# A change to a kernel

A Trainium2 kernel in Tile for eight cores. Each change is traced through the code before it is run; then its result is given, and at the end why.

## The inputs

From the reference program:

~~~python
kernel_name = 'mk_xattn_ffn_d1_seqx_r2_866993'
~~~

The reference program's inputs, by name, type and shape, before any split over the cores:

~~~text
x: bfloat16 [8, 512, 512]
ctx_1024: bfloat16 [8, 77, 512]
L0_xattn_Wq: bfloat16 [512, 512]
L0_xattn_bq: bfloat16 [512]
L0_xattn_Wk: bfloat16 [512, 512]
L0_xattn_bk: bfloat16 [512]
L0_xattn_Wv: bfloat16 [512, 512]
L0_xattn_bv: bfloat16 [512]
L0_ffn_W_qkv: bfloat16 [512, 1536]
L0_ffn_b_qkv: bfloat16 [1536]
L0_ffn_W_gate: bfloat16 [512, 8]
L0_ffn_b_gate: bfloat16 [8]
L0_ffn_W_experts: bfloat16 [8, 512, 512]
L0_ffn_b_experts: bfloat16 [8, 512]
~~~

## The kernel

This version passes the check below. Parts that the changes do not touch are left out, as marked.

~~~python
import concourse.bass as bass
from concourse import mybir
from concourse.libnrt import (
    PhysicalAddress,
    get_dma_mask_from_physical,
    logical_to_physical_core_id,
)
from concourse.masks import make_identity
BF = mybir.dt.bfloat16
F32 = mybir.dt.float32
ACT = mybir.ActivationFunctionType
OP = mybir.AluOpType
AX = mybir.AxisListType
ENG = mybir.EngineType
GROUP = [list(range(8))]
CORES = ("core_a", "core_b", "hbm")
# ... lines 17 to 23 stand in the diff
    mx = wk.tile([128, 1], F32, name="fmx", bufs=1)
    pr = wk.tile([128, S], BF, name="fpr", bufs=1)
    pT = wk.tile([128, 4, 128], BF, name="fpT", bufs=1)
    ri = wk.tile([128, 1], F32, name="fri", bufs=1)
    with tc.For_i(0, 4, 1) as qt, tc.For_i(0, 4, 1) as g:
        for j in range(4):
            sc = psum.tile([128, S], F32, name="fsc", tag="sc")
            tp = psum.tile([128, 4, 128], BF, name="ftp", tag="po0")
            po = psum.tile([128, 33], F32, name="fpo", tag="po1")
            nc.vector.tensor_scalar(qm[:], q2T[:, bass.ds(g, 1), bass.ds(qt * 128, 128)].squeeze(1), blk[:, j : j + 1], None, OP.mult)
            nc.tensor.matmul(sc[:], qm[:], k2T[:, bass.ds(g, 1), :].squeeze(1), start=True, stop=True)
            nc.vector.tensor_reduce(mx[:], sc[:], axis=AX.X, op=OP.max)
            nc.vector.tensor_scalar(mx[:], mx[:], -scale, None, OP.mult)
            nc.scalar.activation(pr[:], sc[:], ACT.Exp, bias=mx[:], scale=scale)
            for kt in range(4):
                nc.tensor.transpose(tp[:, kt, :], pr[:, kt * 128 : (kt + 1) * 128], ident[:])
            nc.vector.tensor_copy(pT[:], tp[:])
            for kt in range(4):
                nc.tensor.matmul(
                    po[:], pT[:, kt, :], vaug[:, kt, bass.ds(g * 4 + j, 1), :].squeeze(1), start=(kt == 0), stop=(kt == 3)
                )
            nc.vector.reciprocal(ri[:], po[:, 32:33])
            nc.vector.tensor_scalar(
                att[:, bass.ds(qt, 1), bass.ds(g * 128 + j * 32, 32)].squeeze(1), po[:, 0:32], ri[:], None, OP.mult
            )
def kernel(tc, ins, outs):
    nc = tc.nc
    out = outs[0]
    x_d = ins["x"][0]
    ext_d = ins["ctx_1024"][0]
    def wt(ap):
        return ap.rearrange("(t p) f -> p t f", p=128)
    with (
        tc.sbuf_pool(name="const", bufs=1) as cst,
        tc.sbuf_pool(name="wts", bufs=1) as wp,
        tc.sbuf_pool(name="act", bufs=1) as ap_,
        tc.sbuf_pool(name="work", bufs=2) as wk,
        tc.sbuf_pool(name="es", bufs=3) as esp,
# ... lines 62 to 71 stand in the diff
        wg = wp.tile([128, 4, NE], BF, name="wg")
        we = wp.tile([128, NE, 4, D], BF, name="we")
        rows = wp.tile([12, 128], BF, name="rows")
        bvb = cst.tile([128, D], BF, name="bvb")
        bv2b = cst.tile([128, D], BF, name="bv2b")
        bgb = cst.tile([128, NE], BF, name="bgb")
# ... lines 78 to 89 stand in the diff
        wqkv_d = wt(ins["L0_ffn_W_qkv"][:, :])
        for j in (2, 1, 0):
            nc.sync.dma_start(out=wqkv[:, :, j * D : (j + 1) * D], in_=wqkv_d[:, :, j * D : (j + 1) * D])
        nc.sync.dma_start(out=bv2b[:], in_=ins["L0_ffn_b_qkv"][2 * D : 3 * D].partition_broadcast(128))
        nc.sync.dma_start(out=bex[:], in_=ins["L0_ffn_b_experts"][:, :])
        for e in range(NE):
            nc.sync.dma_start(out=we[:, e], in_=wt(ins["L0_ffn_W_experts"][e]))
        zt = cst.tile([128, S], BF, name="zt")
        nc.vector.memset(zt[:], 0.0)
        negh = cst.tile([128, 4], F32, name="negh")
        nc.vector.memset(negh[:], -0.5)
        iota8 = cst.tile([128, NE], F32, name="iota8")
        nc.gpsimd.iota(iota8[:], pattern=[[1, NE]], base=0, channel_multiplier=0, allow_small_or_imprecise_dtypes=True)
        blk = cst.tile([128, 4], F32, name="blk")
        nc.gpsimd.memset(blk[:], 1.0)
        nc.gpsimd.affine_select(
            out=blk[:], in_=blk[:], pattern=[[-32, 4]], base=0, channel_multiplier=1, compare_op=OP.is_ge, fill=0.0
        )
        nc.gpsimd.affine_select(
            out=blk[:], in_=blk[:], pattern=[[32, 4]], base=31, channel_multiplier=-1, compare_op=OP.is_ge, fill=0.0
# ... lines 110 to 115 stand in the diff
        xb = ap_.tile([128, 4, D], BF, name="xb", tag="xb")
        x1 = ap_.tile([128, 4, D], BF, name="x1")
        h = ap_.tile([128, 4, D], BF, name="h", tag="h")
        hT = ap_.tile([128, 4, S], BF, name="hT")
        h2 = ap_.tile([128, 4, D], BF, name="h2")
        h2T = ap_.tile([128, 4, S], BF, name="h2T")
        x1b = ap_.tile([128, 4, D], BF, name="x1b", tag="xb")
# ... lines 123 to 129 stand in the diff
        with tc.manual_schedule(engines={ENG.PE, ENG.Activation, ENG.DVE, ENG.Pool}):
            with tc.psum_pool(name="psA", bufs=1) as psA:
                def tpt():
# ... lines 133 to 152 stand in the diff
                def rstd(q):
                    nc.gpsimd.tensor_tensor(rs[:, q], sd[:, q], negh[:, q], OP.pow)
                def norm(t):
                    nc.vector.tensor_scalar(
# ... lines 157 to 162 stand in the diff
                    tp = tpt()
                    for c in range(4):
                        nc.tensor.transpose(tp[:, c, :], src[:, t, c * 128 : (c + 1) * 128], ident[:])
                    if dve:
# ... lines 167 to 287 stand in the diff
                for t in range(4):
                    nc.gpsimd.tensor_tensor(xb[:, t, :], x[:, t, :], bvb[:], OP.add)
                def x1_mm(t):
                    px = mmt()
                    nc.tensor.matmul(px[:], dg[:, t, :], vtok[:, t, :], start=True, stop=False)
                    nc.tensor.matmul(px[:], eT[:, t, :], vext[:], start=False, stop=True)
                    return px
                def x1_ev(t, px):
                    nc.vector.scalar_tensor_tensor(
                        x1[:, t, :], px[:], rr[:, t : t + 1], xb[:, t, :], OP.mult, OP.add,
                        accum_out=xs[:, t : t + 1],
                    )
                def x1_stat(t):
                    nc.vector.tensor_scalar(xs[:, t : t + 1], xs[:, t : t + 1], -1.0 / D, None, OP.mult)
                    jk = wk.tile([128, D], BF, name="jk")
                    nc.scalar.activation(
                        jk[:], x1[:, t, :], ACT.Square, bias=xs[:, t : t + 1], accum_out=sq[:, t : t + 1]
                    )
                def x1_var(t):
                    nc.vector.tensor_scalar(sd[:, t : t + 1], sq[:, t : t + 1], 1.0 / D, EPS, OP.mult, OP.add)
                def x1_norm(t):
                    nc.vector.tensor_scalar(
                        h2[:, t, :], x1[:, t, :], xs[:, t : t + 1], rs[:, t : t + 1], OP.add, OP.mult
                    )
                def x1_bn(t):
                    nc.vector.bn_stats(st[:, t, :], x1[:, t, :])
                def x1_bn_norm(t):
                    nc.vector.tensor_scalar(
                        h2[:, t, :], x1[:, t, :], mv[:, t, 0:1], rs[:, t : t + 1], OP.subtract, OP.mult
                    )
                def gate_mm(i):
                    pg = psA.tile([128, 2, NE], F32, name="pg", tag="ss", bufs=2)
# ... lines 320 to 326 left out
                def gate_ev(i, pg):
                    nc.vector.tensor_tensor(
                        lg[:, 2 * i : 2 * i + 2, :], pg[:], bgb[:].unsqueeze(1).to_broadcast([128, 2, NE]), OP.add
                    )
                def v_ops(pool, t, eng):
                    cell = {}
                    def mm(a):
                        if a == 0:
                            cell["pv"] = pool.tile(
                                [128, D], F32, name="pv2", tag="mm" if pool is psA else "pm", bufs=4 if pool is psA else 2
                            )
                        nc.tensor.matmul(
                            cell["pv"][:], h2T[:, a, t * 128 : (t + 1) * 128], wqkv[:, a, 2 * D :],
                            start=(a == 0), stop=(a == 3),
                        )
                        if a == 3:
                            src = cell["pv"][:].rearrange("p (h d) -> p h d", d=32)
                            if eng is nc.scalar:
                                eng.copy(vaug[:, t, :, 0:32], src)
                            else:
                                eng.tensor_copy(vaug[:, t, :, 0:32], src)
                    return [(lambda a=a: mm(a)) for a in range(4)]
                mq = wk.tile([128, 2, 4], F32, name="mq", bufs=1)
                def qk_ops(pool, c, j, lo=0, hi=S):
                    cell = {}
                    def mm(a):
                        if a == 0:
                            cell["pq"] = pool.tile(
                                [128, S], F32, name="pq2", tag="mm" if pool is psA else "pm", bufs=4 if pool is psA else 2
                            )
                        pq = cell["pq"]
                        nc.tensor.matmul(
                            pq[:, lo:hi], wqkv[:, a, j * D + c * 128 : j * D + (c + 1) * 128], h2T[:, a, lo:hi],
                            start=(a == 0), stop=(a == 3),
                        )
                        if a == 3 and pool is not psA:
                            qk_ev(c, j, pq, lo, hi)
                    return cell, [(lambda a=a: mm(a)) for a in range(4)]
                def qk_ev_act(c, j, pq, lo, hi):
                    nc.scalar.activation(
                        (q2T, k2T)[j][:, c, lo:hi], pq[:, lo:hi], ACT.Identity, bias=bT[:, 4 + 4 * j + c : 5 + 4 * j + c]
                    )
                def qk_ev(c, j, pq, lo, hi):
                    nc.vector.tensor_scalar(
                        (q2T, k2T)[j][:, c, lo:hi], pq[:, lo:hi], bT[:, 4 + 4 * j + c : 5 + 4 * j + c], None, OP.add
                    )
                def qk_abs(c, j):
                    nc.vector.tensor_reduce(
                        mq[:, j, c : c + 1], (q2T, k2T)[j][:, c, :], axis=AX.X, op=OP.max, apply_absolute_value=True
                    )
                pe_ = mmt()
# ... lines 378 to 436 stand in the diff
                    cell, fs = qk_ops(psA, 0, j, 256, 512)
                    for f in fs:
                        f()
                    qk_ev(0, j, cell["pq"], 256, 512)
                gate_ev(0, pg0)
                gate_ev(1, pg1)
                for t in range(4):
                    nc.gpsimd.tensor_tensor(x1b[:, t, :], x1[:, t, :], bv2b[:], OP.add)
            m8 = wk.tile([128, 4, NE], F32, name="m8", bufs=1)
            i8 = wk.tile([128, 4, NE], mybir.dt.uint32, name="i8", bufs=1)
            i8f = wk.tile([128, 4, 2], F32, name="i8f", bufs=1)
            ge = wk.tile([128, 4, NE], F32, name="ge", bufs=1)
            gs = wk.tile([128, 4], F32, name="gs", bufs=1)
            k0 = wk.tile([128, 4, NE], F32, name="k0", bufs=1)
            k1 = wk.tile([128, 4, NE], F32, name="k1", bufs=1)
            comb = wk.tile([128, 4, NE], BF, name="comb", bufs=1)
            for t in range(4):
                nc.vector.max(m8[:, t, :], lg[:, t, :])
            nc.vector.tensor_tensor(ge[:], lg[:], m8[:, :, 0:1].to_broadcast([128, 4, NE]), OP.subtract)
# ... lines 456 to 458 left out
            iob = iota8[:].unsqueeze(1).to_broadcast([128, 4, NE])
            nc.vector.tensor_tensor(k0[:], iob, i8f[:, :, 0:1].to_broadcast([128, 4, NE]), OP.is_equal)
            nc.vector.tensor_tensor(k1[:], iob, i8f[:, :, 1:2].to_broadcast([128, 4, NE]), OP.is_equal)
            nc.vector.tensor_tensor(k0[:], k0[:], k1[:], OP.add)
            def gate_exp():
                nc.scalar.activation(ge[:], ge[:], ACT.Exp)
            def gate_comb():
                nc.vector.tensor_reduce(gs[:], ge[:], axis=AX.X, op=OP.add)
                nc.vector.reciprocal(gs[:], gs[:])
                nc.vector.tensor_tensor(k0[:], k0[:], ge[:], OP.mult)
                nc.vector.tensor_tensor(comb[:], k0[:], gs[:].unsqueeze(2).to_broadcast([128, 4, NE]), OP.mult)
            def gate_rest(pool):
                tp = pool.tile([128, 4, 128], BF, name="ctp", tag="pm", bufs=2)
                for t in range(4):
                    nc.tensor.transpose(tp[:NE, t, :], comb[:, t, :], ident[:])
                nc.vector.tensor_copy(cT[:], tp[:NE])
                cdram = nc.dram_tensor("cdram", [NE, S], BF)
                nc.sync.dma_start(out=cdram[:, :], in_=cT[:].rearrange("e t s -> e (t s)"))
                nc.sync.dma_start(
                    out=cb[:],
                    in_=cdram[:, :].rearrange("e s -> (e s)").partition_broadcast(128).rearrange("p (e s) -> p e s", e=NE),
                )
            def hs_ev(e):
                nc.vector.tensor_tensor(hs[:, e], h2T[:], cb[:, e, :].unsqueeze(1).to_broadcast([128, 4, S]), OP.mult)
            recv = [ap_.tile([128, 8, D], BF, name=f"recv{t}") for t in range(4)]
            stage = [ap_.tile([128, D], BF, name=f"stage{t}") for t in range(4)]
            scale = 1.0 / (32.0**0.5)
            with tc.psum_pool(name="psB", bufs=1, reuse_waits="tile") as psB:
                state = {"pm": {}}
                def moe_pm(t):
                    if t not in state["pm"]:
                        state["pm"][t] = psB.tile([128, D], F32, name="pm", tag="pm", bufs=2)
                    return state["pm"][t]
                def moe_ops(t, lo=0, hi=D):
                    def bias():
                        nc.tensor.matmul(moe_pm(t)[:, lo:hi], cT[:, t, :], bex[:, lo:hi], start=True, stop=False)
                    def mm(e, a):
                        nc.tensor.matmul(
                            moe_pm(t)[:, lo:hi], hs[:, e, a, t * 128 : (t + 1) * 128], we[:, e, a, lo:hi],
                            start=False, stop=(e == NE - 1 and a == 3),
                        )
                    return [bias] + [(lambda e=e, a=a: mm(e, a)) for e in range(NE) for a in range(4)]
# ... lines 501 to 509 stand in the diff
                        f()
                    done[0] = min(len(fill), done[0] + n)
                def guard(pb_ap):
                    mp = wk.tile([128, 4], F32, name="mp", bufs=1)
                    mp4 = wk.tile([128, 4, 4], F32, name="mp4", bufs=1)
                    nc.vector.tensor_tensor(mp[:], mq[:, 0, :], mq[:, 1, :], OP.mult)
                    nc.vector.tensor_tensor(
                        mp4[:], mp[:].unsqueeze(2).to_broadcast([128, 4, 4]),
                        blk[:].unsqueeze(1).to_broadcast([128, 4, 4]), OP.mult,
                    )
                    pb = pb_ap
                    nc.tensor.matmul(
                        pb, ones[:], mp4[:].rearrange("p a b -> p (a b)"), start=False, stop=True, skip_group_check=True
                    )
                    fl = wk.tile([1, 1], F32, name="fl", bufs=1)
                    nc.vector.tensor_reduce(fl[:], pb, axis=AX.X, op=OP.max)
                    nc.vector.tensor_scalar(flag[:], fl[:], BOUND / scale, None, OP.is_le)
# ... lines 527 to 535 stand in the diff
                            nc.tensor.matmul(
                                po[qt // 2][:, qt % 2, j, :], es[:, j, qt * 128 : (qt + 1) * 128],
                                vaug[:, kt, 4 * g + j, :],
                                start=(kt == 0 and j == 0 and qt % 2 == 0), stop=(kt == 3), skip_group_check=True,
                            )
                def po_ev(g, po):
                    for i in range(2):
                        ri = wk.tile([128, 2, 4], F32, name="ri")
                        nc.vector.reciprocal(ri[:], po[i][:, :, :, 32])
                        nc.vector.tensor_tensor(
                            att[:, 2 * i : 2 * i + 2, g * 128 : (g + 1) * 128].rearrange("p u (j d) -> p u j d", d=32),
                            po[i][:, :, :, 0:32], ri[:].unsqueeze(3).to_broadcast([128, 2, 4, 32]), OP.mult,
                        )
                for r, (g, kt) in enumerate(units):
                    sc = psB.tile([128, 4, S], F32, name="sc", tag="sc")
                    es = esp.tile([128, 4, S], BF, name="es")
# ... lines 552 to 556 left out
                    for u in range(2):
                        nc.scalar.activation(
                            es[:, 2 * u : 2 * u + 2, :], sc[:, 2 * u : 2 * u + 2, :], ACT.Exp, scale=scale
                        )
                    if r == 0:
                        gate_exp()
                    if pend:
                        av(*pend, 2, 4)
                        if pend[1] == 3:
                            po_ev(pend[0], pend[3])
# ... lines 567 to 579 stand in the diff
                    if r == 14:
                        guard(pot[1][0:1, 264:280])
                    av(g, kt, es, po, 0, 2)
                    pend = (g, kt, es, po)
                av(*pend, 2, 4)
# ... lines 585 to 591 stand in the diff
                            dst = logical_to_physical_core_id(arm.logical - me, arm.node_id_4, trn_type="TRN2")
                            if me:
                                pa = PhysicalAddress.from_phys(dst, node_id=arm.node_id_4)
                                cc.remote_dma(
                                    recv[t][:, me, lo:hi], stage[t][:, lo:hi], remote_sem=cc.sems[i], pid=pa.pnc,
                                    routing_id=pa.rid, dma_engine_mask=get_dma_mask_from_physical(arm.pa.phys, dst),
                                )
                            else:
                                cc.wait_entry_barrier(synchronizes=[recv[t][:, :, lo:hi]])
# ... lines 601 to 606 left out
                                nc.sync.dma_start(out=rows_t[:, 0, :], in_=stage[t][:, lo:hi])
                                cc.wait_inc(cc.sems[i], n, acquire=[recv[t][:, :, lo:hi]])
                                nc.sync.dma_start(out=rows_t[:, 1:, :], in_=recv[t][:, 1:, lo:hi])
                    safe = nc.values_load(
                        flag[:], min_val=0, max_val=1,
                        skip_runtime_bounds_check_because="the flag is the result of a comparison",
# ... lines 613 to 627 stand in the diff
                                state["pm"].pop(3, None)
                                for f in moe_ops(3, lo, hi):
                                    f()
                                send(3 + k, 3, lo, hi)
~~~

## The check

Each version is built for the chip and then run in the instruction-level simulator with its race detector on. The run must end, and the outputs must be finite and agree with the reference within bounds. A version can fail by a data race, a semaphore race, a deadlock, NaN or inf, wrong values, a read of memory that it has not written, or a refusal by the build. The simulator fills memory that was never written with NaN and refuses most reads of bytes that still belong to an earlier tile. Tile gives a tile its slot at its first write; tiles of one tag take their slots in the order in which the code first writes them, while other ready work may be reordered; a deadlock over slots is found when the kernel is built.

## Change 1, to the kernel above

~~~diff
--- before.py
+++ after.py
@@ -17,7 +17,7 @@
 D, S, E, H, NE = 512, 512, 77, 16, 8
 EPS = 1e-5
 def input_shard_spec():
-    return {"x": (CORES, None, None), "ctx_1024": (CORES, None, None)}
+    return {"x": (CORES, None, None), "ctx_1024": (CORES, None, None), "L0_xattn_Wk": (CORES, None)}
 BOUND = 60.0
 def fallback(tc, nc, psum, wk, att, q2T, k2T, vaug, blk, ident, scale):
     qm = wk.tile([128, 128], BF, name="fqm", bufs=1)
@@ -62,10 +62,8 @@
     ):
         x = ap_.tile([128, 4, D], BF, name="x")
         xr = wt(x_d)
-        for t in range(4):
-            (nc.scalar if t == 1 else nc.sync).dma_start(out=x[:, t, :], in_=xr[:, t, :])
         wq = wp.tile([128, 4, D], BF, name="wq")
-        wkk = wp.tile([128, 4, D], BF, name="wkk")
+        wks = wp.tile([64, D], BF, name="wks")
         ext = wp.tile([E, D], BF, name="ext")
         wv = wp.tile([128, 4, D], BF, name="wv")
         wqkv = wp.tile([128, 4, 3 * D], BF, name="wqkv")
@@ -78,12 +76,16 @@
         bex = cst.tile([NE, D], BF, name="bex")
         ident = cst.tile([128, 128], BF, name="ident")
         make_identity(nc, ident[:])
-        nc.sync.dma_start(out=wq[:], in_=wt(ins["L0_xattn_Wq"][:, :]))
         nc.gpsimd.dma_start(out=rows[0:4, :], in_=ins["L0_xattn_bq"][:].rearrange("(a b) -> a b", b=128))
+        wq_d = wt(ins["L0_xattn_Wq"][:, :])
+        nc.sync.dma_start(out=wks[:], in_=ins["L0_xattn_Wk"][:, :])
+        for a in range(4):
+            (nc.scalar if a == 1 else nc.sync).dma_start(out=wq[:, a, :], in_=wq_d[:, a, :])
+        for t in range(4):
+            nc.sync.dma_start(out=x[:, t, :], in_=xr[:, t, :])
         nc.gpsimd.dma_start(out=rows[4:12, :], in_=ins["L0_ffn_b_qkv"][0 : 2 * D].rearrange("(a b) -> a b", b=128))
-        nc.sync.dma_start(out=wkk[:], in_=wt(ins["L0_xattn_Wk"][:, :]))
+        nc.sync.dma_start(out=wv[:], in_=wt(ins["L0_xattn_Wv"][:, :]))
         nc.sync.dma_start(out=ext[:], in_=ext_d)
-        nc.sync.dma_start(out=wv[:], in_=wt(ins["L0_xattn_Wv"][:, :]))
         nc.sync.dma_start(out=bvb[:], in_=ins["L0_xattn_bv"][:].partition_broadcast(128))
         nc.sync.dma_start(out=wg[:], in_=wt(ins["L0_ffn_W_gate"][:, :]))
         nc.sync.dma_start(out=bgb[:], in_=ins["L0_ffn_b_gate"][:].partition_broadcast(128))
@@ -110,6 +112,13 @@
         )
         ones = cst.tile([128, 1], F32, name="ones")
         nc.gpsimd.memset(ones[:], 1.0)
+        one1 = cst.tile([1, 1], BF, name="one1")
+        nc.gpsimd.memset(one1[:], 1.0)
+        mine = wp.tile([128, 5, 64], BF, name="mine")
+        nc.gpsimd.memset(mine[:, 4, :], 0.0)
+        every = wp.tile([128, 5, 8, 64], BF, name="every")
+        epst = cst.tile([128, 1], F32, name="epst")
+        nc.gpsimd.memset(epst[:], EPS)
         vaug = ap_.tile([128, 4, H, 33], BF, name="vaug")
         nc.gpsimd.memset(vaug[:, :, :, 32:33], 1.0)
         dmy = cst.tile([128, 1], F32, name="dmy")
@@ -123,7 +132,7 @@
         att = ap_.tile([128, 4, D], BF, name="att", tag="vtok")
         q2T = ap_.tile([128, 4, S], BF, name="q2T", tag="qT")
         k2T = ap_.tile([128, 4, S], BF, name="k2T", tag="h")
-        hs = ap_.tile([128, NE, 4, S], BF, name="hs")
+        hs = ap_.tile([128, NE, 4, S], BF, name="hs", tag="hs")
         cb = ap_.tile([128, NE, S], BF, name="cb")
         cT = wk.tile([NE, 4, 128], BF, name="cT", bufs=1)
         flag = wk.tile([1, 1], mybir.dt.int32, name="flag", bufs=1)
@@ -133,20 +142,21 @@
                     return psA.tile([128, 4, 128], BF, name="tp", tag="tp", bufs=2)
                 def mmt():
                     return psA.tile([128, S], F32, name="mm", tag="mm", bufs=4)
-                nc.scalar.activation(dmy[:], negh[:, 0:1], ACT.Exp)
-                wu = mmt()
-                for i in range(9):
-                    nc.tensor.matmul(wu[:], zt[:, :128], zt[:], start=True, stop=True)
+                nc.scalar.activation(dmy[:], epst[:], ACT.Sqrt)
                 st = wk.tile([128, 4, 6], F32, name="st", bufs=1)
                 mv = wk.tile([128, 4, 2], F32, name="mv", bufs=1)
                 sd = wk.tile([128, 4], F32, name="sd", bufs=1)
-                xm = wk.tile([128, 1], F32, name="xm", bufs=1)
                 rs = wk.tile([128, 4], F32, name="rs", bufs=1)
-                wkT = wp.tile([128, 4, D], BF, name="wkT")
                 extT = wp.tile([128, 4, E], BF, name="extT")
                 bT = cst.tile([128, 12], F32, name="bT")
+                bqT = cst.tile([128, 4], BF, name="bqT")
                 def bn(t):
                     nc.vector.bn_stats(st[:, t, :], x[:, t, :])
+                def agg1(t):
+                    nc.vector.bn_aggr(mv[:, t, :], st[:, t, :])
+                    nc.scalar.activation(sd[:, t : t + 1], mv[:, t, 1:2], ACT.Sqrt, bias=epst[:])
+                def rec(t):
+                    nc.vector.reciprocal(rs[:, t : t + 1], sd[:, t : t + 1])
                 def agg(t):
                     nc.vector.bn_aggr(mv[:, t, :], st[:, t, :])
                     nc.vector.tensor_scalar(sd[:, t : t + 1], mv[:, t, 1:2], EPS, None, OP.add)
@@ -157,6 +167,7 @@
                         h[:, t, :], x[:, t, :], mv[:, t, 0:1], rs[:, t : t + 1], OP.subtract, OP.mult
                     )
                 def warm(n):
+                    wu = mmt()
                     for _ in range(n):
                         nc.tensor.matmul(wu[:], zt[:, :128], zt[:], start=True, stop=True)
                 def transp(src, dstT, t, dve=False):
@@ -167,121 +178,130 @@
                         nc.vector.tensor_copy(dstT[:, :, t * 128 : (t + 1) * 128], tp[:])
                     else:
                         nc.scalar.copy(dstT[:, :, t * 128 : (t + 1) * 128], tp[:])
-                def wk_tr(hh):
+                warm(8)
+                wqT = ap_.tile([128, 4, D], BF, name="wqT", tag="vtok")
+                wkT = wp.tile([128, 4, 64], BF, name="wkT")
+                tp = tpt()
+                for hh in range(4):
+                    nc.tensor.transpose(tp[:, hh, :64], wks[:, hh * 128 : (hh + 1) * 128], ident[:64, :64])
+                nc.vector.tensor_copy(wkT[:], tp[:, :, :64])
+                for a in range(4):
+                    tp = tpt()
+                    for hh in range(4):
+                        nc.tensor.transpose(tp[:, hh, :], wq[:, a, hh * 128 : (hh + 1) * 128], ident[:])
+                    if a % 2 == 0:
+                        nc.vector.tensor_copy(wqT[:, :, a * 128 : (a + 1) * 128], tp[:])
+                    else:
+                        nc.scalar.copy(wqT[:, :, a * 128 : (a + 1) * 128], tp[:])
+                tpb = psA.tile([128, 12], BF, name="tpb", tag="ss", bufs=2)
+                nc.tensor.transpose(tpb[:, 0:4], rows[0:4, :], ident[:4, :4])
+                nc.vector.tensor_copy(bqT[:], tpb[:, 0:4])
+                pb_ = psA.tile([1, 64], F32, name="pb_", tag="ss", bufs=2)
+                for hh in range(4):
+                    nc.tensor.matmul(pb_[:], bqT[:, hh : hh + 1], wkT[:, hh, :], start=(hh == 0), stop=(hh == 3))
+                nc.vector.tensor_copy(mine[0:1, 4, :], pb_[:])
+                pm_ = psA.tile([128, 4, 64], F32, name="pm_", tag="mm", bufs=4)
+                for a in range(4):
+                    for hh in range(4):
+                        nc.tensor.matmul(
+                            pm_[:, a, :], wqT[:, hh, a * 128 : (a + 1) * 128], wkT[:, hh, :],
+                            start=(hh == 0), stop=(hh == 3),
+                        )
+                nc.scalar.copy(mine[:, 0:4, :], pm_[:])
+                vext = wk.tile([E, D], BF, name="vext", bufs=1)
+                vtok = ap_.tile([128, 4, D], BF, name="vtok", tag="vtok")
+                def v_tok(t, dve=False):
+                    pv = mmt()
+                    for a in range(4):
+                        nc.tensor.matmul(
+                            pv[:], hT[:, a, t * 128 : (t + 1) * 128], wv[:, a, :], start=(a == 0), stop=(a == 3)
+                        )
+                    (nc.vector.tensor_copy if dve else nc.scalar.copy)(vtok[:, t, :], pv[:])
+                with tc.collective(replica_groups=GROUP, shared_outs=[every[:]], sems=1) as cc0:
+                    cc0.remote_dma_broadcast_einops(every[:], mine[:], remote_sem=cc0.sems[0], repeat="R p a j -> S p a R j")
+                    bn(0)
+                    bn(1)
+                    agg1(0)
+                    agg1(1)
+                    bn(2)
+                    rec(0)
+                    norm(0)
+                    agg1(2)
+                    transp(h, hT, 0)
+                    bn(3)
+                    rec(1)
+                    norm(1)
+                    agg1(3)
+                    transp(h, hT, 1)
+                    rec(2)
+                    norm(2)
+                    nc.scalar.activation(dmy[:], sd[:, 3:4], ACT.Exp, scale=0.0)
+                    v_tok(0)
+                    transp(h, hT, 2, dve=True)
+                    rec(3)
+                    norm(3)
+                    transp(h, hT, 3, dve=True)
+                    v_tok(1)
                     tp = tpt()
                     for a in range(4):
-                        nc.tensor.transpose(tp[:, a, :], wkk[:, a, hh * 128 : (hh + 1) * 128], ident[:])
-                    nc.scalar.copy(wkT[:, hh, :], tp[:].rearrange("p a b -> p (a b)"))
-                bn(0)
-                jk = wk.tile([128, D], BF, name="jk")
-                nc.scalar.activation(jk[:], x[:, 1, :], ACT.Copy, accum_out=xm[:])
-                nc.scalar.activation(mv[:, 1, 0:1], xm[:], ACT.Copy, scale=1.0 / D)
-                nc.scalar.activation(xm[:], xm[:], ACT.Copy, scale=-1.0 / D)
-                jk = wk.tile([128, D], BF, name="jk")
-                nc.scalar.activation(jk[:], x[:, 1, :], ACT.Square, bias=xm[:], accum_out=mv[:, 1, 1:2])
-                nc.scalar.activation(sd[:, 1:2], mv[:, 1, 1:2], ACT.Copy, scale=1.0 / D, bias=EPS)
-                bn(2)
-                agg(0)
-                rstd(slice(0, 1))
-                bn(3)
-                agg(2)
-                rstd(slice(2, 3))
-                norm(0)
-                transp(h, hT, 0)
-                rstd(slice(1, 2))
-                agg(3)
-                rstd(slice(3, 4))
-                norm(2)
-                warm(1)
-                transp(h, hT, 2)
-                norm(1)
-                transp(h, hT, 1)
-                norm(3)
-                warm(1)
-                tpb = psA.tile([128, 12], BF, name="tpb", tag="ss", bufs=2)
-                nc.tensor.transpose(tpb[:], rows[:], ident[:12, :12])
-                transp(h, hT, 3, dve=True)
-                nc.vector.tensor_copy(bT[:], tpb[:])
-                kx = wk.tile([128, 4, E], BF, name="kx", bufs=1)
-                qT = ap_.tile([128, 4, S], BF, name="qT", tag="qT")
+                        nc.tensor.transpose(tp[:, a, :E], ext[:, a * 128 : (a + 1) * 128], ident[:E, :E])
+                    nc.vector.tensor_copy(extT[:], tp[:, :, :E])
+                    tpb2 = psA.tile([128, 12], BF, name="tpb2", tag="ss", bufs=2)
+                    nc.tensor.transpose(tpb2[:], rows[:], ident[:12, :12])
+                    nc.vector.tensor_copy(bT[:], tpb2[:])
+                    cc0.wait_inc(cc0.sems[0], 16, acquire=[every[:]])
+                pbt = psA.tile([128, 4], F32, name="pbt", tag="ss", bufs=2)
                 for c in range(4):
-                    pq = mmt()
+                    nc.tensor.matmul(
+                        pbt[:, c : c + 1], every[0:1, 4, 2 * c : 2 * c + 2, :].rearrange("p r j -> p (r j)"), one1[:], start=True, stop=True
+                    )
+                bpT = wk.tile([128, 4], F32, name="bpT", bufs=1)
+                nc.vector.tensor_copy(bpT[:], pbt[:])
+                pT = ap_.tile([128, 4, S], BF, name="pT", tag="qT")
+                prod = ap_.tile([128, 4, S], F32, name="prod", tag="hs")
+                for c in range(4):
+                    pp = mmt()
                     for a in range(4):
                         nc.tensor.matmul(
-                            pq[:], wq[:, a, c * 128 : (c + 1) * 128], hT[:, a, :], start=(a == 0), stop=(a == 3)
-                        )
-                    nc.vector.tensor_scalar(qT[:, c, :], pq[:], bT[:, c : c + 1], None, OP.add)
-                    wk_tr(c)
-                    if c == 2:
-                        tp = tpt()
-                        for a in range(4):
-                            nc.tensor.transpose(tp[:, a, :E], ext[:, a * 128 : (a + 1) * 128], ident[:E, :E])
-                        nc.scalar.copy(extT[:], tp[:, :, :E])
-                pk = psA.tile([128, 4, E], F32, name="pk", tag="mm", bufs=4)
-                for hh in range(4):
-                    for a in range(4):
-                        nc.tensor.matmul(
-                            pk[:, hh, :], wkk[:, a, hh * 128 : (hh + 1) * 128], extT[:, a, :],
+                            pp[:], every[:, a, 2 * c : 2 * c + 2, :].rearrange("p r j -> p (r j)"), hT[:, a, :],
                             start=(a == 0), stop=(a == 3),
                         )
-                nc.scalar.copy(kx[:], pk[:])
-                vext = wk.tile([E, D], BF, name="vext", bufs=1)
-                vtok = ap_.tile([128, 4, D], BF, name="vtok", tag="vtok")
-                sself = wk.tile([128, 4], F32, name="sself", bufs=1)
-                mx = wk.tile([128, 4], F32, name="mx", bufs=1)
+                    nc.scalar.activation(pT[:, c, :], pp[:], ACT.Identity, bias=bpT[:, c : c + 1])
+                    nc.vector.scalar_tensor_tensor(
+                        prod[:, c, :], pp[:], bpT[:, c : c + 1], hT[:, c, :], OP.add, OP.mult
+                    )
+                pe_ = mmt()
+                for a in range(4):
+                    nc.tensor.matmul(pe_[:E, :], extT[:, a, :], wv[:, a, :], start=(a == 0), stop=(a == 3))
+                nc.scalar.copy(vext[:], pe_[:E, :])
+                ps_s = psA.tile([128, 4, E + 1], F32, name="ps_s", tag="ss", bufs=2)
+                for t in range(4):
+                    q = slice(t * 128, (t + 1) * 128)
+                    for c in range(4):
+                        nc.tensor.matmul(ps_s[:, t, :E], pT[:, c, q], extT[:, c, :], start=(c == 0), stop=(c == 3))
+                    for c in range(4):
+                        nc.tensor.matmul(ps_s[:, t, E : E + 1], prod[:, c, q], ones[:], start=(c == 0), stop=(c == 3))
                 nm = wk.tile([128, 4], F32, name="nm", bufs=1)
-                e0 = wk.tile([128, 4], F32, name="e0", bufs=1)
-                ee = wk.tile([128, 4, E], BF, name="ee", bufs=1)
+                ee = wk.tile([128, 4, E + 1], BF, name="ee", bufs=1)
                 ssum = wk.tile([128, 4], F32, name="ssum", bufs=1)
                 rr = wk.tile([128, 4], F32, name="rr", bufs=1)
                 dg = wk.tile([128, 4, 128], BF, name="dg", bufs=1)
                 eT = wk.tile([E, 4, 128], BF, name="eT", bufs=1)
-                ps_s = [None, None]
-                def scores(i):
-                    ps_s[i] = psA.tile([128, 2, E], F32, name="ps_s", tag="ss", bufs=2)
-                    pps = []
-                    for t in (2 * i, 2 * i + 1):
-                        pp = mmt()
-                        pps.append(pp)
-                        for hh in range(4):
-                            lw = qT[:, hh, t * 128 : (t + 1) * 128]
-                            nc.tensor.matmul(ps_s[i][:, t % 2, :], lw, kx[:, hh, :], start=(hh == 0), stop=(hh == 3))
-                            nc.tensor.matmul(pp[:], lw, wkT[:, hh, :], start=(hh == 0), stop=(hh == 3))
-                    return pps
-                def self_score(t, pp):
-                    jk = wk.tile([128, D], BF, name="jk")
-                    nc.vector.tensor_tensor_reduce(
-                        out=jk[:], in0=pp[:], in1=h[:, t, :], op0=OP.mult, op1=OP.add, scale=1.0, scalar=0.0,
-                        accum_out=sself[:, t : t + 1],
-                    )
-                def softmax(i):
-                    q = slice(2 * i, 2 * i + 2)
-                    nc.vector.tensor_reduce(mx[:, q], ps_s[i][:], axis=AX.X, op=OP.max)
-                    nc.vector.tensor_tensor(mx[:, q], mx[:, q], sself[:, q], OP.max)
-                    nc.vector.tensor_tensor(e0[:, q], sself[:, q], mx[:, q], OP.subtract)
-                    nc.vector.tensor_scalar(nm[:, q], mx[:, q], -1.0, None, OP.mult)
-                    nc.scalar.activation(e0[:, q], e0[:, q], ACT.Exp)
-                    for t in (2 * i, 2 * i + 1):
-                        nc.scalar.activation(
-                            ee[:, t, :], ps_s[i][:, t % 2, :], ACT.Exp, bias=nm[:, t : t + 1],
-                            accum_out=ssum[:, t : t + 1],
-                        )
-                    for t in (2 * i, 2 * i + 1):
-                        nc.vector.tensor_scalar(dg[:, t, :], ident[:], e0[:, t : t + 1], None, OP.mult)
-                    nc.vector.tensor_tensor(ssum[:, q], ssum[:, q], e0[:, q], OP.add)
-                    nc.vector.reciprocal(rr[:, q], ssum[:, q])
+                nc.vector.tensor_reduce(nm[:], ps_s[:], axis=AX.X, op=OP.max, negate=True)
+                for t in range(4):
+                    nc.scalar.activation(
+                        ee[:, t, :], ps_s[:, t, :], ACT.Exp, bias=nm[:, t : t + 1], accum_out=ssum[:, t : t + 1]
+                    )
+                v_tok(2)
+                v_tok(3, dve=True)
                 def e_tr(i):
                     tp = tpt()
                     for t in (2 * i, 2 * i + 1):
-                        nc.tensor.transpose(tp[:E, t % 2, :], ee[:, t, :], ident[:])
+                        nc.tensor.transpose(tp[:E, t % 2, :], ee[:, t, :E], ident[:])
+                    for t in (2 * i, 2 * i + 1):
+                        nc.vector.tensor_scalar(dg[:, t, :], ident[:], ee[:, t, E : E + 1], None, OP.mult)
                     nc.vector.tensor_copy(eT[:, 2 * i : 2 * i + 2, :], tp[:E, 0:2, :])
-                def v_tok(t):
-                    pv = mmt()
-                    for a in range(4):
-                        nc.tensor.matmul(
-                            pv[:], hT[:, a, t * 128 : (t + 1) * 128], wv[:, a, :], start=(a == 0), stop=(a == 3)
-                        )
-                    nc.scalar.copy(vtok[:, t, :], pv[:])
+                    nc.vector.reciprocal(rr[:, 2 * i : 2 * i + 2], ssum[:, 2 * i : 2 * i + 2])
                 xs = wk.tile([128, 4], F32, name="xs", bufs=1)
                 sq = wk.tile([128, 4], F32, name="sq", bufs=1)
                 lg = wk.tile([128, 4, NE], F32, name="lg", bufs=1)
@@ -378,59 +398,44 @@
                 for a in range(4):
                     nc.tensor.matmul(pe_[:E, :], extT[:, a, :], wv[:, a, :], start=(a == 0), stop=(a == 3))
                 nc.scalar.copy(vext[:], pe_[:E, :])
-                pp = scores(0)
-                self_score(0, pp[0])
-                self_score(1, pp[1])
-                softmax(0)
-                v_tok(0)
-                v_tok(1)
                 e_tr(0)
                 px = [x1_mm(0), x1_mm(1)]
                 x1_ev(0, px[0])
                 x1_stat(0)
+                e_tr(1)
+                px += [x1_mm(2), x1_mm(3)]
                 x1_ev(1, px[1])
                 x1_bn(1)
+                x1_ev(2, px[2])
+                x1_stat(2)
                 x1_var(0)
                 agg(1)
                 rstd(slice(0, 2))
-                pp = scores(1)
-                self_score(2, pp[0])
-                v_tok(2)
-                self_score(3, pp[1])
+                x1_ev(3, px[3])
+                x1_stat(3)
                 x1_norm(0)
                 x1_bn_norm(1)
-                v_tok(3)
-                softmax(1)
+                warm(4)
                 transp(h2, h2T, 0)
                 transp(h2, h2T, 1)
-                e_tr(1)
-                px = [x1_mm(2), x1_mm(3)]
+                x1_var(2)
+                x1_var(3)
+                rstd(slice(2, 4))
+                x1_norm(2)
+                x1_norm(3)
                 pg0 = gate_mm(0)
-                for f in v_ops(psA, 0, nc.scalar):
-                    f()
-                x1_ev(2, px[0])
-                x1_stat(2)
-                x1_ev(3, px[1])
-                x1_bn(3)
-                x1_var(2)
-                agg(3)
-                rstd(slice(2, 4))
-                for f in v_ops(psA, 1, nc.scalar):
-                    f()
-                x1_norm(2)
-                x1_bn_norm(3)
+                for t in range(2):
+                    for f in v_ops(psA, t, nc.scalar):
+                        f()
                 halves = []
-                for c in range(2):
-                    for j in (1, 0):
-                        cell, fs = qk_ops(psA, c, j, 0, 256)
-                        for f in fs:
-                            f()
-                        halves.append((c, j, cell))
-                for c, j, cell in halves[:2]:
-                    qk_ev_act(c, j, cell["pq"], 0, 256)
+                for j in (1, 0):
+                    cell, fs = qk_ops(psA, 0, j, 0, 256)
+                    for f in fs:
+                        f()
+                    halves.append((0, j, cell))
                 transp(h2, h2T, 2)
                 transp(h2, h2T, 3, dve=True)
-                for c, j, cell in halves[2:]:
+                for c, j, cell in halves:
                     qk_ev_act(c, j, cell["pq"], 0, 256)
                 pg1 = gate_mm(1)
                 for j in (0, 1):
@@ -501,9 +506,14 @@
                 fill = v_ops(psB, 2, nc.vector) + v_ops(psB, 3, nc.vector)
                 for c in range(1, 4):
                     for j in (1, 0):
-                        fill += qk_ops(psB, c, j, 256 if c == 1 else 0, S)[1]
-                m0 = moe_ops(0)
-                fill += m0 + moe_ops(1)
+                        fill += qk_ops(psB, c, j)[1]
+                def moe_ev(t):
+                    nc.vector.tensor_tensor(stage[t][:], moe_pm(t)[:], x1b[:, t, :], OP.add)
+                mark = []
+                for t in range(2):
+                    fill += moe_ops(t) + [lambda t=t: moe_ev(t)]
+                    mark.append(len(fill))
+                fill += moe_ops(2)
                 done = [0]
                 def filler(n):
                     for f in fill[done[0] : done[0] + n]:
@@ -527,9 +537,9 @@
                 po = None
                 units = [(g, kt) for g in range(4) for kt in range(4)]
                 pend = None
-                HS = {5: (0,), 6: (1, 2), 7: (3,), 8: (4,), 9: (5, 6), 10: (7,)}
+                HS = {4: (0,), 5: (1,), 6: (2, 3), 7: (4,), 8: (5, 6), 9: (7,)}
                 ABS = {10: 0, 11: 1, 12: 2, 13: 3}
-                FILL = [5, 5, 6, 6] + [5] * 7 + [6] * 5
+                FILL = [5, 5, 5, 6, 6, 5] + [6] * 10
                 def av(g, kt, es, po, j0, j1):
                     for j in range(j0, j1):
                         for qt in range(4):
@@ -567,13 +577,13 @@
                     if kt == 0:
                         pot = [psB.tile([128, 280], F32, name=f"po{i}", tag=f"po{i}") for i in range(2)]
                         po = [p[:, :264].rearrange("p (u j d) -> p u j d", u=2, j=4) for p in pot]
+                    if r == 2:
+                        gate_rest(psB)
                     for e in HS.get(r, ()):
                         hs_ev(e)
                     filler(FILL[r])
                     if r == 0:
                         gate_comb()
-                    if r == 1:
-                        gate_rest(psB)
                     if r in ABS:
                         qk_abs(ABS[r], 0)
                         qk_abs(ABS[r], 1)
@@ -585,7 +595,10 @@
                 po_ev(pend[0], pend[3])
                 with tc.collective(replica_groups=GROUP, shared_outs=[r[:] for r in recv], sems=5) as cc:
                     def send(i, t, lo, hi):
-                        nc.vector.tensor_tensor(stage[t][:, lo:hi], moe_pm(t)[:, lo:hi], x1b[:, t, lo:hi], OP.add)
+                        if t < 2:
+                            nc.vector.tensor_tensor(stage[t][:], stage[t][:], att[:, t, :], OP.add)
+                        else:
+                            nc.vector.tensor_tensor(stage[t][:, lo:hi], moe_pm(t)[:, lo:hi], x1b[:, t, lo:hi], OP.add)
                         rows_t = out[:, t * 128 : (t + 1) * 128, lo:hi].rearrange("r p d -> p r d")
                         for arm in tc.SwitchCoreId([ENG.Pool, ENG.SP], n=256):
                             me = arm.logical % 8
@@ -613,15 +626,14 @@
                     )
                     with tc.If(safe < 1):
                         fallback(tc, nc, psB, wk, att, q2T, k2T, vaug, blk, ident, scale)
-                    for t in range(4):
+                    for t in (2, 3):
                         nc.gpsimd.tensor_tensor(x1b[:, t, :], att[:, t, :], x1b[:, t, :], OP.add)
-                    filler(len(fill))
                     for t in range(4):
                         if t < 2:
+                            filler(max(0, mark[t] - done[0]))
                             send(t, t, 0, D)
                         elif t == 2:
-                            for f in moe_ops(2):
-                                f()
+                            filler(len(fill))
                             send(2, 2, 0, D)
                         else:
                             for k, (lo, hi) in enumerate(((0, D // 2), (D // 2, D))):
~~~

### Trace

1. Hunks in order:
   - The shard spec gains `L0_xattn_Wk`.
   - `wkk` becomes `wks` [64, D], and the loads are reordered.
   - New tiles are `one1`, `mine` [128,5,64], `every` [128,5,8,64] and `epst`. `hs` gets tag `hs`.
   - The head of psA is rewritten: Sqrt statistics, `wqT` (tag `vtok`), a first collective `cc0`, `pT` (tag `qT`), `prod` F32 (tag `hs`), one `ps_s` and one `ee` with E+1 columns.
   - The x1 and h2 order changes, and only c=0 halves stay in psA.
   - `fill` gains `moe_ev` and `moe_ops(2)`. `HS`, `FILL` and the place of `gate_rest` change.
   - `send` adds `att` for t<2, and the `x1b` update covers t=2,3 only.

2. Algebra. Does the product replace q·k? `wks` holds 64 rows, 512/8. `pm_[:, a, :]` sums `wqT[:, hh, a*128..]` against `wkT[:, hh, :]` over hh, so core R holds Wq·Wkᵀ in columns 64R..64R+63. The pattern "R p a j -> S p a R j" places source R at `every[:, :, R, :]`. Chunk c reads R = 2c, 2c+1, which is rows 128c..128c+127 of Wk. For c=0 that is R 0,1 and for c=3 it is R 6,7. `pp` is therefore (Wq Wkᵀ)ᵀhᵀ. `pb_` gives Wk·bq, sent in row 4. Score = p·ext, and self = sum of p·h through `prod` and `ones`. This equals the old q·k terms.

3. Bytes of `mine` and `every`. `memset(mine[:, 4, :], 0.0)` covers row 4, DVE overwrites partition 0 of it, and ACT writes rows 0..3. The sent tile is fully written. Every R of `every` is named by the broadcast, and its first local read follows `cc0.wait_inc(cc0.sems[0], 16, acquire=[every[:]])`.

4. Is 16 the right count? Sixteen engines shared among eight destinations would give two increments per source, and 8·2 = 16. The helper's division and its entry handshake are not printed, and the Trainium skill does not say. The printed line declares `shared_outs=[every[:]]` and acquires the tile. `every` has its own name and slot, so no earlier local tile lies under a remote write. `mine` is never rewritten. Each core sends before it waits for the arrivals, so the eight cores form no cycle over that count. This stays the least visible point.

5. Shared slots.
   - `wqT`, `vtok`, `att` are first written in that order. The last read of `wqT` is the `pm_` matmuls, ahead of `v_tok(0)`; `att` comes after `x1_mm`.
   - `prod` (8 KiB) precedes `hs` (32 KiB), and its reader `ps_s` is far earlier than `hs_ev(0)`.
   - `pT` precedes `q2T`, and its reads end at `ps_s`. `h` precedes `k2T`, and its last reads are now the transposes into `hT`.
   - SBUF: `every` adds 5120 bytes and `mine` 640, while `wkk` and most of `wkT` go, so the total shrinks.

6. PSUM in psA: tp 2, mm 4, ss 2, eight banks. The ss order is tpb, pb_, tpb2, pbt, ps_s, pg0, pg1, each read before the second successor. Can mm lock up? `px` holds four tiles; earlier ones (pp, pe_, v_tok 2 and 3, pe_ again) have evacuations placed before. `x1_mm(2)` needs `eT` from `e_tr(1)`, which sits on DVE behind `x1_ev(0)`; that needs only px[0], already issued on PE. `warm(4)` takes px[0]'s slot after `x1_ev(0)`. v0, v1 and two halves then take four more. No cycle.

7. Several groups in one bank: does a later start spoil `ps_s`? `ps_s` has 4·78·4 = 1248 bytes. Each t closes its E columns before column E starts. The Trainium skill's page "PSUM — Partial Sum Buffer" says the first matmul clears bits over the bank, not data, so closed sums survive. The same closes `pm_` (1024 bytes) and `pbt`.

8. Operands. `prod` and `ones` are both F32. `scalar_tensor_tensor` has one PSUM input, `pp`. ACT and DVE both read `pp`; Tile orders same-bank access of two engines. `ee[:, t, E:E+1]` is a bf16 pointer scalar. The Trainium skill's page "VectorE: DVE Perf Modes" allows a [P,1] scalar in its own dtype. The transposes with E=77 columns zero one half-word at column 77, which `tp[:, :, :E]` does not read.

9. Statistics. `agg1` takes Sqrt with `bias=epst[:]` and `rec` the reciprocal, before each `norm`. On DVE, `rec(0)` stands after bn(2) and waits for ACT's first Sqrt, which depends only on bn_aggr(0). Later `agg(1)` gives `sd` for column 1, and columns 0, 2, 3 come from `x1_stat` and `x1_var`; `rstd` applies Pool's pow to all four. Each `rstd` follows its inputs. `vext` is computed twice from the same operands, and Tile orders the rewrite.

10. Fill count. v: 8, qk: 24, then 34 + 34 + 33 = 133; marks are 66 and 100. FILL cumulates to 5, 10, 15, 21, 27, 32, then six each to 92. c=1 needs ops 8..15, complete in r=3 before its scores at r=4. c=2 ends at op 23 in r=4 and c=3 at op 31 in r=5. v for kt=2 ends in r=0 and kt=3 in r=1.

11. `hs` against `moe_ops`. r=6 runs ops 32..37, needing e=0,1; HS has given 0..3. r=8 reaches matmul index 16, e=4, given in r=7. r=10 reaches index 28, e=7, given in r=9. Does every read have its writer? Yes, each in earlier code. `gate_rest` at r=2 finds ten ops done: v2, v3 closed and one qk tile open, so `ctp` takes the other pm slot; `comb` was written at r=0.

12. Output. `moe_ev(0)` is op 65 in r=11, writing `stage[0]` = pm + x1b. After the loop 92 ops are done, with moe 1 open. `filler(max(0, mark[t] - done[0]))` gives 0 at t=0 and 8 at t=1, completing `moe_ev(1)`. `send` then adds `att`, after the conditional fallback. Is `att` counted twice? No: `x1b` receives it for t=2,3 only, whose rows use pm + x1b. At t=2 `filler(len(fill))` completes moe 2. Two pm slots suffice, and psB has 4+2+2 banks.

13. No printed line yields a fault. The riskiest new access is the read of `every` after remote writes, closed by the acquire at 16. The helper's increments and handshake remain unseen. The forecast is that the version passes, with the residual chance on that count or on a builder check.

Verdict before the run: it passes the check (chance of passing: 72 in 100).

### Result

The version passed the check.

## Why change 1 passed

A near version read memory that it had not written, or went out of bounds:

~~~text
concourse.bass_interp.WorkerFailure: Worker process crashed during simulation: 1 (exit code 1), 2 (exit code 1), 3 (exit code 1), 4 (exit code 1), 5 (exit code 1), 6 (exit code 1), 7 (exit code 1), 8 (exit code 1)
Worker 1 raised RuntimeError: Attempt to read data for sbuf tensor stage1_626 (id: 85) accessed memory that's uninitialized
(The other workers' errors are in this exception's `raised`, and on stderr.)
~~~

From that version to this one:

~~~diff
--- before.py
+++ after.py
@@ -510,6 +510,8 @@
                 def moe_ev(t):
                     nc.vector.tensor_tensor(stage[t][:], moe_pm(t)[:], x1b[:, t, :], OP.add)
+                mark = []
                 for t in range(2):
                     fill += moe_ops(t) + [lambda t=t: moe_ev(t)]
+                    mark.append(len(fill))
                 fill += moe_ops(2)
                 done = [0]
@@ -629,4 +631,5 @@
                     for t in range(4):
                         if t < 2:
+                            filler(max(0, mark[t] - done[0]))
                             send(t, t, 0, D)
                         elif t == 2:
~~~

The place most easily broken is the hand-over of tile 1 from the filler list to `send`. `send` for `t < 2` now reads `stage[t][:]` before writing it, so `moe_ev(t)` must come earlier in code.

The list holds 8 + 24 = 32 operations, then 34 + 34 + 33, 133 in all. `moe_ev(0)` is operation 65 and `moe_ev(1)` operation 99 (from 0), so `mark` is [66, 100]. `FILL` sums to 32 + 60 = 92: the loop runs `moe_ev(0)` but stops 8 short of completing tile 1. `filler(max(0, mark[t] - done[0]))` issues 0 at t=0 and 8 at t=1, the last being `moe_ev(1)`.

The near version lacks `mark` and that call. There `send(1, 1, 0, D)` comes before `filler(len(fill))` at t=2, the first place that would issue `moe_ev(1)`. The message names `stage1` as uninitialized and not `stage0`, which matches 92 lying between 66 and 100.

The deciding rule is from the code and the message: Tile orders conflicting accesses as the code writes them, so a read placed before its tile's first write of those bytes finds memory that the tile has not written.

On a chip. No chip run of this version is shown, and a pass in the simulator leaves that open.

The trace in hindsight. The forecast was right. Step 12 decided it: 92 operations done, 0 then 8 more, `moe_ev(1)` before the read in `send`; these numbers recount correctly.

Step 9 is false in "depends only on bn_aggr(0)": that Sqrt also reads `epst[:]`, filled by `nc.gpsimd.memset(epst[:], EPS)`, which is earlier in code, so no harm follows. Step 6 has the same slip in "that needs only px[0]": `x1_ev(0)` also reads `rr`, which `e_tr(0)` writes, and `xb`, which Pool writes; both writes are earlier in code, so its conclusion stands.

Step 4 guessed at engines shared among destinations. The settled fact is that `repeat=` is a push and each sender adds 2 to every receiver's semaphore, so 8 senders give 16. That, with the pass, settles the doubt on the count left in step 13.

To carry over. When an accumulation moves into a filler list drained in fixed portions, sum the portions against the index of each write, and check that the rest is issued before the first read of that buffer.
